# A change to a kernel

A Trainium2 kernel in raw Bass. Each change is traced through the code before it is run; then its result is given, and at the end why.

## The inputs

From the reference program:

~~~python
kernel_name = 'mk_decoder_preln_d4_seqx_r8_ba68d5'
~~~

The reference program's inputs, by name, type and shape:

~~~text
x: float32 [16, 256, 128]
ctx_1024: float32 [16, 64, 128]
mask_BxS2_bf0: bool [16, 64]
L0_attn_w_in: float32 [384, 128]
L0_attn_b_in: float32 [384]
L0_attn_w_out: float32 [128, 128]
L0_attn_b_out: float32 [128]
L0_xattn_Wq: float32 [16, 128, 8]
L0_xattn_bq: float32 [16, 8]
L0_xattn_Wk: float32 [16, 128, 8]
L0_xattn_bk: float32 [16, 8]
L0_xattn_Wv: float32 [16, 128, 8]
L0_xattn_bv: float32 [16, 8]
L0_xattn_Wo: float32 [128, 128]
L0_xattn_bo: float32 [128]
L0_ffn_gate_w: float32 [16, 128]
L0_ffn_Wg: float32 [16, 256, 128]
L0_ffn_Wu: float32 [16, 256, 128]
L0_ffn_Wd: float32 [16, 128, 256]
L0_ffn_Ws_g: float32 [256, 128]
L0_ffn_Ws_u: float32 [256, 128]
L0_ffn_Ws_d: float32 [128, 256]
L1_attn_Wq: float32 [128, 32]
L1_attn_Wk: float32 [128, 32]
L1_attn_Wvdown: float32 [128, 32]
L1_attn_Wvup: float32 [32, 128]
L1_xattn_Wq: float32 [128, 128]
L1_xattn_bq: float32 [128]
L1_xattn_Wkv: float32 [128, 256]
L1_xattn_bkv: float32 [256]
L1_xattn_Wout: float32 [128, 128]
L1_xattn_bout: float32 [128]
L1_ffn_w1: float32 [512, 128]
L1_ffn_b1: float32 [512]
L1_ffn_w2: float32 [128, 512]
L1_ffn_b2: float32 [128]
L2_attn_w_in: float32 [384, 128]
L2_attn_b_in: float32 [384]
L2_attn_w_out: float32 [128, 128]
L2_attn_b_out: float32 [128]
L2_xattn_ln_g: float32 [128]
L2_xattn_ln_b: float32 [128]
L2_xattn_cln_g: float32 [128]
L2_xattn_cln_b: float32 [128]
L2_xattn_Wq: float32 [128, 1024]
L2_xattn_Wkv: float32 [128, 128]
L2_xattn_Wo: float32 [1024, 128]
L2_xattn_Wff1: float32 [128, 1024]
L2_xattn_Wff2: float32 [512, 128]
L2_ffn_W1: float32 [8, 128, 512]
L2_ffn_b1: float32 [8, 512]
L2_ffn_W2: float32 [8, 512, 128]
L2_ffn_b2: float32 [8, 128]
L2_ffn_Wr: float32 [128, 8]
L2_ffn_br: float32 [8]
L3_attn_Wq: float32 [128, 128]
L3_attn_Wk: float32 [128, 128]
L3_attn_Wv: float32 [128, 128]
L3_attn_Wo: float32 [128, 128]
L3_attn_bo: float32 [128]
L3_xattn_Wq: float32 [128, 128]
L3_xattn_bq: float32 [128]
L3_xattn_Wk: float32 [128, 128]
L3_xattn_bk: float32 [128]
L3_xattn_Wv: float32 [128, 128]
L3_xattn_bv: float32 [128]
L3_xattn_Wp: float32 [128, 128]
L3_xattn_bp: float32 [128]
L3_xattn_scale: float32 [1]
L3_ffn_W: float32 [128, 128]
L3_ffn_Wp: float32 [32, 128]
L3_ffn_bp: float32 [32]
L3_ffn_sim: float32 [32, 4]
L3_ffn_temp: float32 [1]
L3_ffn_Wd0: float32 [1, 128]
L3_ffn_Wu0: float32 [128, 1]
L3_ffn_Wd1: float32 [2, 128]
L3_ffn_Wu1: float32 [128, 2]
L3_ffn_Wd2: float32 [4, 128]
L3_ffn_Wu2: float32 [128, 4]
L3_ffn_Wd3: float32 [8, 128]
L3_ffn_Wu3: float32 [128, 8]
~~~

## The kernel

This version passes the check below. Parts that the changes do not touch are left out, as marked.

~~~python
from contextlib import ExitStack
import concourse.bass as bass
from concourse import mybir
F32 = mybir.dt.float32
F16 = mybir.dt.float16
BF16 = mybir.dt.bfloat16
U8 = mybir.dt.uint8
ACT = mybir.ActivationFunctionType
ALU = mybir.AluOpType
X = mybir.AxisListType.X
P = 128
BATCH, SEQ, D = 16, 256, 128
# ... lines 13 to 15 left out
TILES = SEQ // P
BANK = 512
HEADS, HD = 16, 8
QUADS, SLOTS = 4, 4
EXPERTS, CAP, EXP_F = 16, 32, 256
MOE, MOE_H, MOE_C = 8, 512, 4
# ... lines 22 to 28 left out
MHA = {
    "L0a": dict(nq=64, nk=64, ctx=False),
    "L0x": dict(nq=SEQ, nk=KEYS, ctx=True),
    "L1x": dict(nq=SEQ, nk=KEYS, ctx=True),
    "L2a": dict(nq=SEQ, nk=SEQ, ctx=False),
    "L3a": dict(nq=SEQ, nk=SEQ, ctx=False),
    "L3x": dict(nq=SEQ, nk=KEYS, ctx=True),
}
MHA_ORDER = list(MHA)
BIASED = ("L0a", "L0x", "L1x", "L2a", "L3x")
LAYERS = ["L0a", "L0x", "L0f", "L1a", "L1x", "L1f", "L2a", "L2x", "L2f", "L3a", "L3x", "L3f"]
GROUPS = {
    "base": [("ident", 128), ("lo_q", 1), ("lo_k", 1), ("slot", 1), ("part", 3), ("mask_qk", 64), ("mask_kq", 64),
             ("count", 32), ("spread", 512)],
    **{k: [("wq", 128), ("wk", 128), ("wv", 128), ("wo", 128), ("scale", 1)] for k in MHA},
# ... lines 44 to 58 left out
LOAD_ORDER = ["base", "L3x", "L3f", "L2a", "L0a", "L0x", "L0f", "L1a", "L1x", "L2x", "L2f", "L3a"]
def weight_columns():
    at, where, spans = 0, {}, {}
# ... lines 62 to 69 left out
    where, at = {}, 0
# ... lines 71 to 79 left out
        self.sem, self.value, self.reached = sem, {}, 0
# ... lines 81 to 85 left out
    def at(self, *key):
        return self.value[key]
    def hit(self, *key):
        self.reached += 1
        assert self.value[key] == self.reached, (key, self.value[key], self.reached)
        return 1
# ... lines 92 to 95 left out
def norm_vector(nc, dve, link, S, L):
    for t in range(TILES):
        ins = nc.vector.bn_stats(S.stats[:, t], S.x[:, t])
    link(ins)
    for t in range(TILES):
        ins = nc.vector.bn_aggr(S.mv[:, t], S.stats[:, t])
    link(ins)
    nc.vector.tensor_scalar(S.var[:], S.mv[:, 0:TILES, 1], EPS, None, ALU.add).then_inc(S.V.sem, S.V.hit(L, "var"))
    yield
    dve.wait_ge(S.G.sem, S.G.at(L, "rstd"))
    for t in range(TILES):
        ins = nc.vector.tensor_scalar(S.xn[:, t], S.x[:, t], S.mv[:, t, 0:1], S.rstd[:, t:t + 1],
                                      ALU.subtract, ALU.mult)
# ... lines 109 to 122 left out
        ins = nc.tensor.transpose(S.bank(2)[:, t * P:(t + 1) * P], S.xn[:, t], K.ident)
# ... lines 124 to 133 left out
def first_units(c):
    tiles = max(1, c["nq"] // P)
    blocks = [(t, g) for t in range(tiles) for g in range(QUADS)]
    per = min(BANK // c["nk"], len(blocks))
    return [(j, blocks[a:a + per]) for a in range(0, len(blocks), per) for j in range(SLOTS)]
def second_units(c):
    if c["nk"] == 64:
        return [(j, list(range(QUADS)), 0) for j in range(SLOTS)]
# ... lines 142 to 149 stand in the diff
    sets = u2 // max(1, c["nk"] // P)
# ... lines 151 to 157 stand in the diff
        + second_order(c, lambda u: ("s2", u), lambda n: ("pv", n)) + ["oT", "y"],
        gpsimd=["wide"])
def second_order(c, score, value):
    units, tiles = len(second_units(c)), max(1, c["nk"] // P)
    out = []
    for n in range(units // tiles):
        out += [score(n * tiles + k) for k in range(tiles)]
        if n:
            out.append(value(n - 1))
    return out + [value(units // tiles - 1)]
def project(nc, pe, K, S, L, before):
    c = MHA[L]
    T, V, A, W = S.T, S.V, S.A, K.w
    nq, nk, ps = c["nq"], c["nk"], S.ps
    kt = max(1, nk // P)
# ... lines 173 to 178 left out
    for name, w, part, act_in, n in (("q", wq, 0, S.xnT, nq), ("k", wk, 32, src, nk)):
        biased = L in BIASED or name == "k"
        for g in range(QUADS):
            out = ps[:, (0 if name == "q" else 2) * BANK + g * n:][:, 0:n]
            ins = nc.tensor.matmul(out, w[:, g * P:(g + 1) * P], act_in[:, 0:n], start=True, stop=not biased)
            if biased:
                ins = nc.tensor.matmul(out, rows[part:part + 3, g * P:(g + 1) * P], K.ones_bf[part:part + 3, 0:n],
# ... lines 186 to 190 left out
    pe.wait_ge(V.sem, V.at(L, "kop"))
    if nk == 64:
        for half in range(2):
            out = S.misc[64 * half:64 * half + 64, 0:64].rearrange("p (i c) -> p i c", i=2)
            cols = lambda a: a.rearrange("p (i b c) -> p b i c", i=2, b=2)[:, half]
            ins = nc.tensor.matmul(out, src[:, 0:64], cols(W(L, "wv")), start=True, stop=L not in BIASED)
            if L in BIASED:
                ins = nc.tensor.matmul(out, K.ones_bf[64:67, 0:64], cols(rows[64:67, 0:P]), start=False, stop=True)
    for k in range(kt) if nk > 64 else ():
        out = S.misc[:, k * P:(k + 1) * P]
        ins = nc.tensor.matmul(out, src[:, k * P:(k + 1) * P], W(L, "wv"), start=True, stop=L not in BIASED)
        if L in BIASED:
            ins = nc.tensor.matmul(out, K.ones_bf[64:67, 0:P], rows[64:67, 0:P], start=False, stop=True)
    ins.then_inc(T.sem, T.hit(L, "v"))
def output(nc, pe, K, S, L):
    c = MHA[L]
    T, V, A = S.T, S.V, S.A
    qt, mq, rows = max(1, c["nq"] // P), min(c["nq"], P), K.rows[L]
    yield
    yield
    pe.wait_ge(V.sem, V.at(L, "on"))
    for t in range(qt):
        ins = nc.tensor.transpose(S.bank(0)[:, t * P:t * P + mq], S.on[0:mq, t], K.ident[0:mq, 0:mq])
# ... lines 214 to 217 left out
    for t in range(qt):
        out = S.bank(1)[0:mq, t * P:(t + 1) * P]
        nc.tensor.matmul(out, S.oT[:, t * P:t * P + mq], K.w(L, "wo"), start=True, stop=False)
        ins = nc.tensor.matmul(out, K.ones_bf[64:67, 0:mq], rows[64:67, P:2 * P], start=False, stop=True)
# ... lines 222 to 224 left out
def high_parts(nc, act, S, L):
    c = MHA[L]
    T, V, A = S.T, S.V, S.A
    nq, nk = c["nq"], c["nk"]
    yield
    act.wait_ge(T.sem, T.at(L, "q"))
    nc.scalar.activation(S.hi[:, 0:4 * nq], S.ps[:, 0:4 * nq], ACT.Copy).then_inc(A.sem, A.hit(L, "qh"))
    act.wait_ge(T.sem, T.at(L, "k"))
    nc.scalar.activation(S.hi_k[:, 0:4 * nk], S.ps[:, 2 * BANK:2 * BANK + 4 * nk], ACT.Copy)\
# ... lines 234 to 236 left out
def operands(nc, dve, K, S, L):
    c = MHA[L]
    nq, nk = c["nq"], c["nk"]
    V, A = S.V, S.A
# ... lines 241 to 243 left out
    nc.vector.scalar_tensor_tensor(S.qop[:, 0:4 * nq], S.hi[:, 0:4 * nq], K.w("base", "lo_q"),
                                   S.ps[:, 0:4 * nq], ALU.mult, ALU.add).then_inc(V.sem, V.hit(L, "qop"))
    dve.wait_ge(A.sem, A.at(L, "kh"))
    nc.vector.scalar_tensor_tensor(S.kop[:, 0:4 * nk], S.hi_k[:, 0:4 * nk], K.w("base", "lo_k"),
                                   S.ps[:, 2 * BANK:2 * BANK + 4 * nk], ALU.mult, ALU.add)\
        .then_inc(V.sem, V.hit(L, "kop"))
    yield
def output_turned(nc, act, S, L):
    nq = MHA[L]["nq"]
# ... lines 253 to 256 left out
    nc.scalar.activation(S.oT[:, 0:nq], S.bank(0)[:, 0:nq], ACT.Copy).then_inc(S.A.sem, S.A.hit(L, "oTc"))
# ... lines 258 to 260 left out
def mha_tensor(nc, pe, K, S, L, before):
    c = MHA[L]
    T, V, A, W = S.T, S.V, S.A, K.w
    nq, nk, ps = c["nq"], c["nk"], S.ps
    qt, kt, mq, mk = max(1, nq // P), max(1, nk // P), min(nq, P), min(nk, P)
    src = S.ctxT if c["ctx"] else S.xnT
    yield from project(nc, pe, K, S, L, before)
    for u, (j, blocks) in enumerate(first_units(c)):
        bank, r = S.bank(u % 3), slice(32 * j, 32 * j + 32)
        if u >= 3:
            pe.wait_ge(V.sem, V.at(L, "max", u - 3))
        for n, (t, g) in enumerate(blocks):
            out = bank[0:mq, n * nk:(n + 1) * nk]
            ins = nc.tensor.matmul(out, S.qop[r, g * nq + t * P:][:, 0:mq], S.kop[r, g * nk:(g + 1) * nk],
                                   start=True, stop=L != "L1x")
            if L == "L1x":
                ins = nc.tensor.matmul(out, K.ones_bf[r.start:r.start + 1, 0:mq], S.mask_row[r.start:r.start + 1, :],
                                       start=False, stop=True)
        ins.then_inc(T.sem, T.hit(L, "s1", u))
        if u % 2 == 1:
            yield
    yield
    pe.wait_ge(V.sem, V.at(L, "negm"))
    for t in range(qt):
        for g in range(QUADS):
            ins = nc.tensor.transpose(S.misc_h[:, g * nq + t * P:][:, 0:mq], S.nm[0:mq, t, g], K.ident_h[0:mq, 0:mq])
# ... lines 287 to 293 stand in the diff
        if u < banks:
            pe.wait_ge(V.sem, V.at(L, "qmax"))
        elif L == "L0a":
            pe.wait_ge(V.sem, V.at(L, "masked", u - banks))
        else:
            pe.wait_ge(A.sem, A.at(L, "e", u - banks))
        for n, g in enumerate(groups):
            if nk == 64:
                out = bank[64 * (g % 2):64 * (g % 2) + 64, g // 2 * nq:(g // 2 + 1) * nq]
            else:
                out = bank[:, n * nq:(n + 1) * nq]
            ins = nc.tensor.matmul(out, S.kop[r, g * nk + k * P:][:, 0:mk], S.qop[r, g * nq:(g + 1) * nq],
                                   start=True, stop=True)
# ... lines 307 to 330 stand in the diff
            score(n * kt + k)
        if n:
            value(n - 1)
# ... lines 334 to 345 stand in the diff
        yield
    yield
    yield
    yield
    units = second_units(c)
    for u, (j, groups, k) in enumerate(units):
        cols = 2 * nq
        if L == "L0a":
            act.wait_ge(V.sem, V.at(L, "masked", u))
            scores = S.masked[:, u % 2, 0:cols]
        else:
            act.wait_ge(T.sem, T.at(L, "s2", u))
            scores = S.bank(u % banks)[:, 0:cols]
# ... lines 359 to 371 stand in the diff
def mha_vector(nc, dve, link, K, S, L, before):
    c = MHA[L]
    T, V, A = S.T, S.V, S.A
    nq, nk = c["nq"], c["nk"]
    qt, kt, mq, mk = max(1, nq // P), max(1, nk // P), min(nq, P), min(nk, P)
    yield from operands(nc, dve, K, S, L)
    dve.wait_ge(T.sem, T.at(L, "v"))
# ... lines 379 to 386 stand in the diff
        link(nc.vector.tensor_copy(parts[:, :, 0:HD], values))
        ins = nc.vector.tensor_tensor(parts[:, :, 9:9 + HD], values, parts[:, :, 0:HD], ALU.subtract)
    ins.then_inc(V.sem, V.hit(L, "vaug"))
    for u, (j, blocks) in enumerate(first_units(c)):
        dve.wait_ge(T.sem, T.at(L, "s1", u))
        n = len(blocks)
        scores = S.bank(u % 3)[0:mq, 0:n * nk].rearrange("p (n k) -> p n k", k=nk)
        if L == "L0a":
            if u >= 2:
                dve.wait_ge(V.sem, V.at(L, "max", u - 2))
            mask = K.w("base", "mask_qk")[0:mq].unsqueeze(1).to_broadcast([mq, n, nk])
            summed = S.masked[0:mq, u % 2, 0:n * nk].rearrange("p (n k) -> p n k", k=nk)
            nc.vector.tensor_tensor(summed, scores, mask, ALU.add).then_inc(V.sem, V.hit(L, "sum", u))
            dve.wait_ge(V.sem, V.at(L, "sum", u))
            scores = summed
        t0, g0 = blocks[0]
        if n <= QUADS:
            out = S.negm[0:mq, t0, g0:g0 + n, j]
        else:
            out = S.negm[0:mq, :, :, j]
            scores = scores.rearrange("p (t g) k -> p t g k", g=QUADS)
        nc.vector.tensor_reduce(out, scores, X, ALU.max, negate=True).then_inc(V.sem, V.hit(L, "max", u))
# ... lines 409 to 411 left out
    negm = S.negm[0:mq, 0:qt].rearrange("p t g j -> p (t g j)")
    high, rest = (S.nm[0:mq, 0:qt].rearrange("p t g (j s) -> p (t g j) s", s=32)[:, :, n] for n in (24, 25))
    link(nc.vector.tensor_scalar(high, negm, 1.0 / GUARD, None, ALU.mult))
    nc.vector.scalar_tensor_tensor(rest, negm, 1.0 / GUARD, high, ALU.mult, ALU.subtract)\
        .then_inc(V.sem, V.hit(L, "negm"))
    yield
    yield
    dve.wait_ge(T.sem, T.at(L, "mT"))
    nc.vector.tensor_tensor(S.qop[:, 0:4 * nq], S.misc_h[:, 0:4 * nq], S.qop[:, 0:4 * nq], ALU.add)\
        .then_inc(V.sem, V.hit(L, "qmax"))
    yield
    for u, (j, groups, k) in enumerate(second_units(c)):
        if L == "L0a":
            dve.wait_ge(T.sem, T.at(L, "s2", u))
            if u >= 2:
# ... lines 427 to 456 stand in the diff
    nc.vector.tensor_tensor(S.x[0:mq, 0:qt], S.bank(1)[0:mq, 0:qt * P].rearrange("p (t d) -> p t d", d=P),
                            S.x[0:mq, 0:qt], ALU.add).then_inc(V.sem, V.hit(L, "x"))
    yield
def l2a_plan():
    n = len(first_units(MHA["L2a"]))
    return dict(vector=["qop", "kop"] + [("max", u) for u in range(n)] + ["on", "x"],
                scalar=["qh", "kh"] + [("e", u) for u in range(n)] + ["oTc"],
                tensor=["q", "k", "v"] + [("s1", u) for u in range(n)] + ["oT", "y"], gpsimd=["wide"])
def l2a_tensor(nc, pe, K, S, L, before):
    T, V, A = S.T, S.V, S.A
    yield from project(nc, pe, K, S, L, before)
    for u, (j, blocks) in enumerate(first_units(MHA[L])):
# ... lines 469 to 471 left out
        for n, (t, g) in enumerate(blocks):
            ins = nc.tensor.matmul(S.bank(u % 3)[:, n * SEQ:(n + 1) * SEQ], S.qop[r, g * SEQ + t * P:][:, 0:P],
                                   S.kop[r, g * SEQ:(g + 1) * SEQ], start=True, stop=True)
# ... lines 475 to 478 left out
def l2a_scalar(nc, act, K, S, L, before):
    yield from high_parts(nc, act, S, L)
    for u, (j, blocks) in enumerate(first_units(MHA[L])):
        act.wait_ge(S.V.sem, S.V.at(L, "max", u))
        for n, (t, g) in enumerate(blocks):
            ins = nc.scalar.activation(S.e[:, u % 4, n * SEQ:(n + 1) * SEQ], S.bank(u % 3)[:, n * SEQ:(n + 1) * SEQ],
                                       ACT.Exp, bias=S.negm[:, t, g, j:j + 1], accum_out=S.den[:, t, 4 * g + j:][:, 0:1])
# ... lines 486 to 489 left out
def l2a_vector(nc, dve, link, K, S, L, before):
    T, V, A = S.T, S.V, S.A
    yield from operands(nc, dve, K, S, L)
    units = first_units(MHA[L])
    for u, (j, blocks) in enumerate(units):
        dve.wait_ge(T.sem, T.at(L, "s1", u))
        t, g = blocks[0]
        nc.vector.tensor_reduce(S.negm[:, t, g:g + 2, j], S.bank(u % 3).rearrange("p (n k) -> p n k", k=SEQ), X,
# ... lines 498 to 501 left out
    dve.wait_ge(A.sem, A.at(L, "e", len(units) - 1))
    link(nc.vector.reciprocal(S.rden[:], S.den[:]))
    link(nc.vector.tensor_tensor(S.rden[:], S.rden[:], S.den[:], ALU.mult))
    nc.vector.tensor_tensor(S.on[:].rearrange("p t (h d) -> p t h d", d=HD),
                            S.misc[:, 0:SEQ].rearrange("p (t h d) -> p t h d", t=TILES, d=HD),
                            S.rden[:].unsqueeze(3).to_broadcast([P, TILES, HEADS, HD]), ALU.mult)\
        .then_inc(V.sem, V.hit(L, "on"))
# ... lines 509 to 517 left out
def widen(nc, pool, K, S, L):
    for i, name in enumerate(("wq", "wk")):
        ins = nc.gpsimd.tensor_copy(
            S.wide[:, i * 512:(i + 1) * 512].rearrange("p (h r d) -> p h r d", r=4, d=HD)[:, :, 0:3],
            K.w(L, name).rearrange("p (h d) -> p h d", d=HD).unsqueeze(2).to_broadcast([P, HEADS, 3, HD]))
# ... lines 523 to 528 left out
def mha_gpsimd(nc, pool, K, S, L, before):
# ... lines 530 to 532 left out
    for _ in range(11 + len(first_units(c)) // 2 + len(second_units(c)) // max(1, c["nk"] // P)):
        yield
L1A_PLAN = dict(tensor=["qk", "v", "s", "pT", "y"], scalar=["qkc", "e", "pTc"], vector=["vc", "max", "x"], gpsimd=[])
def l1a_tensor(nc, pe, K, S, L, before):
    T, V, A, W = S.T, S.V, S.A, K.w
# ... lines 538 to 543 left out
        ins = nc.tensor.matmul(S.bank(1)[:, t * P:(t + 1) * P], S.xnT[:, t * P:(t + 1) * P], K.wv_1a[:],
                               start=True, stop=True)
# ... lines 546 to 550 left out
        ins = nc.tensor.matmul(S.bank(0)[:, t * SEQ:(t + 1) * SEQ], S.ef[0:32, 1024 + t * P:1024 + (t + 1) * P],
                               S.ef[0:32, 1024 + SEQ:1024 + 2 * SEQ], start=True, stop=True)
# ... lines 553 to 565 left out
    for t in range(TILES):
        for k in range(TILES):
            ins = nc.tensor.matmul(S.misc[:, t * P:(t + 1) * P], S.scratch[:, 1024 + k * SEQ + t * P:][:, 0:P],
# ... lines 569 to 572 left out
def l1a_scalar(nc, act, K, S, L, before):
    T, V, A = S.T, S.V, S.A
# ... lines 575 to 580 left out
    for t in range(TILES):
        ins = nc.scalar.activation(S.scratch[:, 512 + t * SEQ:512 + (t + 1) * SEQ],
                                   S.scratch[:, t * SEQ:(t + 1) * SEQ], ACT.Exp, bias=S.small[:, t:t + 1],
# ... lines 584 to 591 left out
def l1a_vector(nc, dve, link, K, S, L, before):
    T, V, A = S.T, S.V, S.A
# ... lines 594 to 598 left out
    z, zero, masked = S.ef[:, 0:512], S.ef[:, 512:1024], S.scratch[:, 0:512]
    dve.wait_ge(T.sem, T.at(L, "s"))
    link(nc.vector.scalar_tensor_tensor(z, S.bank(0), 32.0 ** -0.5, K.causal[:], ALU.mult, ALU.mult))
    link(nc.vector.tensor_scalar(zero, z, 0.0, LOWEST, ALU.is_equal, ALU.mult))
    link(nc.vector.tensor_tensor(masked, z, zero, ALU.add))
    nc.vector.tensor_reduce(S.small[:, 0:2], masked.rearrange("p (t k) -> p t k", t=TILES), X, ALU.max, negate=True)\
# ... lines 605 to 608 left out
    link(nc.vector.reciprocal(S.small[:, 4:6], S.small[:, 2:4]))
# ... lines 610 to 612 left out
    for t in range(TILES):
        ins = nc.vector.scalar_tensor_tensor(S.x[:, t], S.misc[:, t * P:(t + 1) * P], S.small[:, 4 + t:5 + t],
                                             S.x[:, t], ALU.mult, ALU.add)
# ... lines 616 to 624 left out
def l0f_tensor(nc, pe, K, S, L, before):
    T, V, A, W = S.T, S.V, S.A, K.w
    K.loaded(pe, L)
    pe.wait_ge(A.sem, A.at(before, "xnT"))
    for t in range(TILES):
        ins = nc.tensor.matmul(S.misc[:, t * EXPERTS:(t + 1) * EXPERTS], S.xnT[:, t * P:(t + 1) * P], W(L, "gate"),
# ... lines 631 to 636 left out
        ins = nc.tensor.transpose(S.bank(0)[0:EXPERTS, t * P:(t + 1) * P], S.score[:, t], K.ident)
# ... lines 638 to 642 left out
        ins = nc.tensor.transpose(S.bank(1)[:, t * EXPERTS:(t + 1) * EXPERTS], S.selT[0:EXPERTS, t * P:(t + 1) * P],
                                  K.ident[0:EXPERTS, 0:EXPERTS])
# ... lines 645 to 653 left out
        ins = nc.tensor.matmul(S.bank(0)[0:EXPERTS, 0:SEQ], S.sel_bf[:, k], K.upto[:, k], start=k == 0,
                               stop=k == TILES - 1)
# ... lines 656 to 658 left out
    pe.wait_ge(V.sem, V.at(L, "P"))
    for t in range(TILES):
        ins = nc.tensor.matmul(S.bank(1), S.xn[:, t], S.ef[:, t * 512:(t + 1) * 512], start=t == 0,
                               stop=t == TILES - 1)
    ins.then_inc(T.sem, T.hit(L, "xt"))
    for c in range(4):
        ins = nc.tensor.matmul(S.ps[:, 1024 + c * SEQ:1024 + (c + 1) * SEQ], W("base", "spread")[0:EXPERTS, c * P:(c + 1) * P],
                               S.sT[0:EXPERTS], start=True, stop=True)
# ... lines 667 to 672 left out
        ins = nc.tensor.matmul(S.ps[:, c * SEQ:(c + 1) * SEQ], K.spread_bf[0:EXPERTS, c * P:(c + 1) * P],
                               S.rmT[0:EXPERTS], start=True, stop=True)
# ... lines 675 to 691 left out
        ins = nc.tensor.matmul(S.bank(3)[:, f * SEQ:(f + 1) * SEQ], W(L, "sg")[:, f * P:(f + 1) * P], S.xnT[:],
                               start=True, stop=True)
# ... lines 694 to 706 left out
        ins = nc.tensor.matmul(S.bank(0)[:, f * SEQ:(f + 1) * SEQ], W(L, "su")[:, f * P:(f + 1) * P], S.xnT[:],
                               start=True, stop=True)
# ... lines 709 to 724 left out
def l0f_scalar(nc, act, K, S, L, before):
    T, V, A = S.T, S.V, S.A
# ... lines 727 to 729 left out
    nc.scalar.activation(S.score[:], S.dist[:], ACT.Exp).then_inc(A.sem, A.hit(L, "ex"))
# ... lines 731 to 739 left out
    nc.scalar.activation(S.scratch[:, 1024:2048], S.ps[:, 1024:2048], ACT.Copy).then_inc(A.sem, A.hit(L, "sbc"))
# ... lines 741 to 744 left out
    nc.scalar.activation(S.scratch[:, 1024:2048], S.ps[:, 1024:2048], ACT.Gelu).then_inc(A.sem, A.hit(L, "gl"))
# ... lines 746 to 756 left out
    T, V, A = S.T, S.V, S.A
# ... lines 758 to 778 left out
        link(nc.vector.match_replace(out=S.work[0:EXPERTS, 1 - n % 2], in_to_replace=S.best[0:EXPERTS],
                                     in_values=S.work[0:EXPERTS, n % 2], imm_value=-1.0))
# ... lines 781 to 797 left out
        ins = nc.vector.tensor_tensor(
            S.ef[:, t * 512:(t + 1) * 512].rearrange("p (e s) -> p e s", s=CAP),
            K.w("base", "count").unsqueeze(1).to_broadcast([P, EXPERTS, CAP]),
            S.rank[:, t].unsqueeze(2).to_broadcast([P, EXPERTS, CAP]), ALU.is_equal)
    ins.then_inc(V.sem, V.hit(L, "P"))
# ... lines 803 to 835 left out
    T, V, A = S.T, S.V, S.A
# ... lines 837 to 839 left out
        ins = nc.tensor.matmul(S.ps[:, c * SEQ:(c + 1) * SEQ], K.w1q[:, c * P:(c + 1) * P], S.hi_bf[:, 0:SEQ],
                               start=True, stop=True)
# ... lines 842 to 851 left out
        ins = nc.tensor.matmul(out, K.ones_bf[0:1, 0:P], K.b2q[0:1], start=False, stop=True)
# ... lines 853 to 855 left out
def l1f_scalar(nc, act, K, S, L, before):
    T, V, A = S.T, S.V, S.A
    yield
    yield
    for n in range(2):
        act.wait_ge(T.sem, T.at(L, "up%d" % n))
        for c in (2 * n, 2 * n + 1):
            ins = nc.scalar.activation(S.scratch[:, c * SEQ:(c + 1) * SEQ], S.ps[:, c * SEQ:(c + 1) * SEQ], ACT.Relu,
                                       bias=K.b1q[:, c:c + 1], scale=1.0 / 64)
# ... lines 865 to 867 left out
def l1f_vector(nc, dve, link, K, S, L, before):
    T, V, A = S.T, S.V, S.A
# ... lines 870 to 876 left out
    for n in range(2):
        dve.wait_ge(A.sem, A.at(L, "r%d" % n))
        part = slice(n * 512, (n + 1) * 512)
# ... lines 880 to 887 left out
        ins = nc.vector.scalar_tensor_tensor(S.x[:, t], S.misc[:, t * P:(t + 1) * P], 1.0 / 1024, S.x[:, t],
                                             ALU.mult, ALU.add)
# ... lines 890 to 907 left out
def l2x_tensor(nc, pe, K, S, L, before):
    T, V, A, W = S.T, S.V, S.A, K.w
# ... lines 910 to 936 left out
    for u in range(4):
        t, half = u // 2, u % 2
        r = slice(64 * half, 64 * half + 64)
        pe.wait_ge(A.sem, A.at(L, "qc", 1))
        if u == 0:
            pe.wait_ge(V.sem, V.at(L, "vaug"))
# ... lines 943 to 951 left out
    pe.wait_ge(V.sem, V.at(L, "negm"))
    for t in range(TILES):
        ins = nc.tensor.transpose(S.misc_bf[:, t * P:(t + 1) * P], S.nm2[:, t].rearrange("p j s -> p (j s)"),
                                  K.ident_bf)
# ... lines 956 to 963 left out
        for half in range(2):
# ... lines 965 to 973 left out
    for t in range(TILES):
# ... lines 975 to 985 left out
        pe.wait_ge(V.sem, V.at(L, "on", 3 * t + 2))
# ... lines 987 to 1014 left out
def l2x_scalar(nc, act, K, S, L, before):
    T, V, A, W = S.T, S.V, S.A, K.w
# ... lines 1017 to 1025 left out
    nc.scalar.activation(S.kT[:], S.misc[:, 0:KEYS], ACT.Copy).then_inc(A.sem, A.hit(L, "kc"))
# ... lines 1027 to 1037 left out
    for u in range(4):
        act.wait_ge(T.sem, T.at(L, "s2", u))
        nc.scalar.activation(S.e[:, u], S.bank(u % 3), ACT.Exp, scale=64.0 ** -0.5).then_inc(A.sem, A.hit(L, "e", u))
        if u % 2:
            yield
    for t in range(TILES):
# ... lines 1044 to 1046 left out
        nc.scalar.activation(S.oT2_all(t), S.ps[:, 0:1024], ACT.Copy).then_inc(A.sem, A.hit(L, "oT%d" % t))
# ... lines 1048 to 1056 left out
def l2x_vector(nc, dve, link, K, S, L, before):
    T, V, A = S.T, S.V, S.A
# ... lines 1059 to 1065 left out
    nc.vector.tensor_scalar(S.var3[:], S.mv[:, :, 1], EPS, None, ALU.add).then_inc(V.sem, V.hit(L, "var2"))
# ... lines 1067 to 1071 left out
    nc.vector.tensor_scalar(S.cn[0:KEYS], S.ctx[0:KEYS], S.mv[0:KEYS, 2, 0:1], S.rstd3[0:KEYS, 2:3],
                            ALU.subtract, ALU.mult).then_inc(V.sem, V.hit(L, "xn2"))
# ... lines 1074 to 1078 left out
    nc.vector.tensor_copy(S.vpair[64:128, 65:129], S.bank(0)[64:128, 0:64]).then_inc(V.sem, V.hit(L, "vaug"))
# ... lines 1080 to 1089 left out
    nc.vector.tensor_tensor(S.nm2[:, :, :, 8:16], S.negm2[:], S.nm2[:, :, :, 0:8], ALU.subtract)\
        .then_inc(V.sem, V.hit(L, "negm"))
    for _ in range(5):
        yield
    for t in range(TILES):
        yield
        for n, (a0, a1) in enumerate(PAIR_BANKS):
# ... lines 1097 to 1100 left out
            nc.vector.tensor_tensor(
                S.scratch[:, t * 1024 + a0 * P:t * 1024 + a1 * P].rearrange("p (h d) -> p h d", d=64), o[:, :, 0:64],
                S.small[:, 0:m].unsqueeze(2).to_broadcast([P, m, 64]), ALU.mult).then_inc(V.sem, V.hit(L, "on", 3 * t + n))
            dve.wait_ge(V.sem, V.at(L, "on", 3 * t + n))
# ... lines 1105 to 1122 left out
def l2f_tensor(nc, pe, K, S, L, before):
    T, V, A, W = S.T, S.V, S.A, K.w
# ... lines 1125 to 1130 left out
        ins = nc.tensor.matmul(out, K.ones_bf[96:99, 0:P], rows[96:99, 0:MOE], start=False, stop=True)
    ins.then_inc(T.sem, T.hit(L, "lg"))
    yield
    def down(e):
# ... lines 1135 to 1139 left out
        part = 32 * (e // 4)
# ... lines 1141 to 1165 left out
def l2f_scalar(nc, act, K, S, L, before):
    T, V, A, W = S.T, S.V, S.A, K.w
    act.wait_ge(V.sem, V.at(L, "d"))
    nc.scalar.activation(S.gate[:], S.gate_d[:], ACT.Exp).then_inc(A.sem, A.hit(L, "ex"))
    yield
    for e in range(MOE):
        for i in range(2):
# ... lines 1173 to 1176 left out
            for c in range(2):
                ins = nc.scalar.activation(S.scratch[:, (e % 2) * 1024 + (2 * i + c) * SEQ:][:, 0:SEQ],
                                           S.bank(n % 3)[:, c * SEQ:(c + 1) * SEQ], ACT.Gelu,
                                           bias=W(L, "b1")[:, e * MOE_C + 2 * i + c:][:, 0:1])
# ... lines 1181 to 1186 left out
    T, V, A = S.T, S.V, S.A
# ... lines 1188 to 1190 left out
        ins = nc.vector.max(S.best8[:, t], S.logit[:, t])
# ... lines 1192 to 1221 left out
def l3f_gpsimd(nc, pool, K, S, L, before):
# ... lines 1223 to 1225 left out
    nc.gpsimd.tensor_tensor(S.small[:, 2:4], S.small[:, 0:2], K.half[:], ALU.pow).then_inc(S.G.sem, S.G.hit(L, "nrm"))
    for _ in range(8):
        yield
def l3f_tensor(nc, pe, K, S, L, before):
    T, V, A, W = S.T, S.V, S.A, K.w
# ... lines 1231 to 1238 left out
    for t in range(TILES):
# ... lines 1240 to 1243 left out
        ins = nc.tensor.matmul(S.misc[:, 15 * t:15 * t + 15], S.xnT[:, tok], W(L, "down"), start=True, stop=True)
# ... lines 1245 to 1249 left out
        ins = nc.tensor.transpose(S.bank(0)[0:15, t * P:(t + 1) * P], S.scratch[:, 1024 + 15 * t:1024 + 15 * t + 15],
                                  K.ident)
# ... lines 1252 to 1258 left out
        ins = nc.tensor.matmul(S.bank(1)[:, tok], S.scratch[0:15, 512 + t * P:][:, 0:P], W(L, "up")[0:15],
                               start=False, stop=True)
# ... lines 1261 to 1263 left out
def l3f_scalar(nc, act, K, S, L, before):
    T, V, A, W = S.T, S.V, S.A, K.w
    yield
    act.wait_ge(T.sem, T.at(L, "pj"))
    nc.scalar.activation(S.scratch[0:32, 0:SEQ], S.bank(0)[0:32, 0:SEQ], ACT.Identity, bias=W(L, "bp")[0:32])\
# ... lines 1269 to 1272 left out
    nc.scalar.activation(S.top4[:, 1], S.top4[:, 0], ACT.Exp).then_inc(A.sem, A.hit(L, "ex"))
# ... lines 1274 to 1279 left out
def l3f_vector(nc, dve, link, K, S, L, before):
    T, V, A = S.T, S.V, S.A
# ... lines 1282 to 1295 left out
    link(nc.vector.reciprocal(S.small[:, 6:8], S.small[:, 4:6]))
    link(nc.vector.tensor_tensor(lg, raw[:, :, 0:4], S.small[:, 6:8].unsqueeze(2).to_broadcast([P, 2, 4]), ALU.mult))
    link(nc.vector.tensor_tensor(lg, lg, K.route[:].unsqueeze(1).to_broadcast([P, 2, 4]), ALU.mult))
    link(nc.vector.tensor_reduce(S.small[:, 8:10], lg, X, ALU.max, negate=True))
    nc.vector.tensor_tensor(lg, lg, S.small[:, 8:10].unsqueeze(2).to_broadcast([P, 2, 4]), ALU.add)\
# ... lines 1301 to 1303 left out
    first, seen = S.top4[:, 3], S.small[:, 10:12].unsqueeze(2)
# ... lines 1305 to 1312 left out
    link(nc.vector.tensor_reduce(S.small[:, 12:14], ex, X, ALU.add))
    link(nc.vector.reciprocal(S.small[:, 14:16], S.small[:, 12:14]))
    link(nc.vector.tensor_tensor(first, first, ex, ALU.mult))
    link(nc.vector.tensor_tensor(first, first, S.small[:, 14:16].unsqueeze(2).to_broadcast([P, 2, 4]), ALU.mult))
    z = S.misc[:, 0:30].rearrange("p (t r) -> p t r", t=TILES)
    zs = S.scratch[:, 1024:1054].rearrange("p (t r) -> p t r", t=TILES)
    at = 0
    for e, r in enumerate(RANKS):
        ins = nc.vector.tensor_tensor(zs[:, :, at:at + r], z[:, :, at:at + r],
                                      first[:, :, e:e + 1].to_broadcast([P, 2, r]), ALU.mult)
# ... lines 1323 to 1342 left out
def decoder(nc, x, ctx, ctx_t, mask_row, mask_col, weights, raw, sel2, upto, causal, out):
    where, spans, columns = weight_columns()
    with ExitStack() as stack:
        def sb(name, shape, dt=F32):
            return stack.enter_context(nc.sbuf_tensor(name, shape, dt))
        def sem(name):
            return stack.enter_context(nc.semaphore(name))
# ... lines 1350 to 1353 left out
        K.causal = sb("causal", [P, TILES * SEQ], BF16)
# ... lines 1355 to 1357 left out
        K.ident_h = sb("ident_h", [P, P], F16)
# ... lines 1359 to 1362 left out
        K.half = sb("half", [P, 2])
# ... lines 1364 to 1386 left out
        for n in range(STREAMS):
            S = Stream()
            def tile(name, shape, dt=F32):
                return sb("%s_%d" % (name, n), shape, dt)
            S.x = x_sb[:, n]
            S.xn, S.xnT = tile("xn", [P, TILES, P]), tile("xnT", [P, SEQ])
            ops = tile("operands", [P, 2048], F16)
            S.qop, S.kop = ops[:, 0:1024], ops[:, 1024:2048]
            S.kop_bf = ops[:, 1024:2048].bitcast(BF16)
            ops32 = ops[:, :].bitcast(F32)
            S.wide = tile("wide", [P, 1024])
            S.e = tile("e", [P, 4, 512])
            S.ef = S.e[:, :, :].rearrange("p a b -> p (a b)")
            S.scratch = tile("scratch", [P, 2048])
# ... lines 1401 to 1413 stand in the diff
            S.rden, S.den = tile("rden", [P, TILES, HEADS]), tile("den", [P, TILES, HEADS])
            S.ctx, S.ctxT = tile("ctx", [KEYS, P]), tile("ctxT", [P, KEYS])
            S.cn, S.cnT, S.kT = tile("cn", [KEYS, P]), tile("cnT", [P, KEYS]), tile("kT", [P, KEYS])
            S.vpair = tile("vpair", [P, 130])
            S.mask_row_u8, S.mask_col_u8 = tile("mask_row_u8", [P, KEYS], U8), tile("mask_col_u8", [P, 1], U8)
            S.mask_row, S.mask_col = tile("mask_row", [P, KEYS], BF16), tile("mask_col", [P, 1])
            S.stats, S.mv = tile("stats", [P, 3, 6]), tile("mv", [P, 3, 2])
            S.var, S.rstd, S.var3, S.rstd3 = (tile("var", [P, 2]), tile("rstd", [P, 2]), tile("var3", [P, 3]),
# ... lines 1422 to 1431 left out
            S.ps = stack.enter_context(nc.psum_tensor("ps_%d" % n, [P, 4 * BANK], F32))
            S.bank = lambda i, ps=S.ps: ps[:, i * BANK:(i + 1) * BANK]
            S.misc = S.bank(3)
            S.misc_bf, S.misc_h = S.misc.bitcast(BF16), S.misc.bitcast(F16)
# ... lines 1436 to 1453 left out
        setup(nc, K, streams, w, weights_sb, spans, weights_loaded, weights, raw, (sel2, upto, causal), consts_loaded,
              setup_chain, setup_tensor, setup_scalar, setup_done, pool_ready, first_inputs)
        steps = {}
        def run(kind, eng, link=None):
# ... lines 1458 to 1498 left out
        with nc.Fori(0, ROUNDS) as r:
            with nc.Block() as block:
                @block.sync
                def _(sp):
                    for n, S in enumerate(streams):
# ... lines 1504 to 1507 left out
                    for n, S in enumerate(streams):
# ... lines 1509 to 1524 left out
                    def link(ins):
                        links[0] += 1
                        ins.then_inc(chain, 1)
                        dve.wait_ge(chain, links[0])
# ... lines 1529 to 1537 left out
def setup(nc, K, streams, w, weights_sb, spans, weights_loaded, weights, raw, consts, consts_loaded,
# ... lines 1539 to 1542 left out
        at, n = raw_at[key]
        return streams[at // RAW_HALF].scratch[:, at % RAW_HALF:at % RAW_HALF + n]
    with nc.Block() as block:
        @block.sync
        def _(sp):
            for g in LOAD_ORDER:
                a, b = spans[g]
                sp.dma_start(weights_sb[:, a:b], weights[:, a:b]).then_inc(weights_loaded[g], 16)
                if g == "base":
                    for dst, src in zip((K.sel2, K.upto, K.causal), consts):
                        sp.dma_start(dst[:], src).then_inc(consts_loaded, 16)
                    for n, S in enumerate(streams):
# ... lines 1555 to 1558 left out
        def _(pool):
            nc.gpsimd.memset(K.neg_half[:], -0.5)
            nc.gpsimd.memset(K.neg_half3[:], -0.5)
            nc.gpsimd.memset(K.half[:], 0.5)
            nc.gpsimd.memset(K.half4[:], 0.5).then_inc(pool_ready, 1)
            for S in streams:
# ... lines 1565 to 1567 left out
                nc.gpsimd.memset(S.vaug[:, :, :, HD], 1.0)
                nc.gpsimd.memset(S.vaug[:, :, :, 2 * HD + 1], 0.0)
# ... lines 1570 to 1585 left out
        def _(act):
            K.loaded(act, "L3f")
            act.wait_ge(setup_chain, 2 + 6 * STREAMS)
            nc.scalar.activation(K.route_scale[:], K.temp_cut[:], ACT.Exp).then_inc(setup_scalar, 1)
        @block.vector
        def _(dve):
            links = [0]
            def link(ins):
                links[0] += 1
                ins.then_inc(setup_chain, 1)
                dve.wait_ge(setup_chain, links[0])
            for g in early:
                K.loaded(dve, g)
            link(nc.vector.memset(K.ones[:], 1.0))
# ... lines 1600 to 1606 stand in the diff
            link(nc.vector.tensor_scalar(K.temp_cut[:], w("L3f", "temp"), HOTTEST, None, ALU.min))
            link(nc.vector.tensor_tensor(K.sim2[0:32], w("L3f", "sim")[0:32], w("L3f", "sim")[0:32], ALU.mult))
            dve.wait_ge(setup_tensor, 2)
            nc.vector.tensor_copy(K.tmp[:, 0:4], streams[0].bank(1)[:, 0:4]).then_inc(setup_done, 1)
            dve.wait_ge(setup_done, 2)
            link(nc.vector.tensor_scalar(K.tmp[:, 0:4], K.tmp[:, 4:8], 1e-12, None, ALU.max))
            link(nc.vector.reciprocal(K.tmp[:, 4:8], K.tmp[:, 0:4]))
            dve.wait_ge(setup_scalar, 1)
            link(nc.vector.tensor_scalar(K.route[:], K.tmp[:, 4:8], K.route_scale[:, 0:1], None, ALU.mult))
            link(nc.vector.tensor_copy(K.wv_1a[:], streams[0].bank(0)[:, 0:P]))
            link(nc.vector.tensor_scalar(w("L3x", "wq"), w("L3x", "wq"), w("L3x", "scale"), None, ALU.mult))
            dve.wait_ge(consts_loaded, 16 * (3 + STREAMS))
            for a in (w("L2a", "wq"), raw_sb("L2a", "rows")[0:3, 0:P]):
                link(nc.vector.tensor_scalar(a, a, HD ** -0.5, None, ALU.mult))
            link(nc.vector.tensor_scalar(raw_sb("L3x", "rows")[0:3, 0:P], raw_sb("L3x", "rows")[0:3, 0:P],
                                         w("L3x", "scale")[0:3], None, ALU.mult))
            for L in (*MHA, "L2f"):
                src = raw_sb(L, "rows")
                n = src.shape[1]
                part, rest, total = (streams[0].ef[:, i * 512:i * 512 + n] for i in range(3))
                bf = streams[1].ef[:, 0:256].bitcast(BF16)[:, 0:n]
                link(nc.vector.tensor_copy(rest, src))
                for i in range(3):
                    link(nc.vector.tensor_copy(bf, rest))
                    link(nc.vector.tensor_copy(part, bf))
                    link(nc.vector.tensor_tensor(rest, rest, part, ALU.subtract))
                    if i == 0:
                        link(nc.vector.tensor_scalar(total, part, w("base", "part")[:, 0:1], None, ALU.mult))
                    else:
                        link(nc.vector.scalar_tensor_tensor(total, part, w("base", "part")[:, i:i + 1], total,
                                                            ALU.mult, ALU.add))
# ... lines 1638 to 1640 left out
                for p in (0, 32):
                    copies = K.rows[L][p:p + 3].rearrange("p (h r d) -> p h r d", r=4, d=HD)
                    link(nc.vector.memset(copies[:, :, 3], 0.0))
                    link(nc.vector.tensor_copy(
                        copies[:, :, 0:3], total[p:p + 3, 0:P].rearrange("p (h d) -> p h d", d=HD).unsqueeze(2)
                        .to_broadcast([3, HEADS, 3, HD])))
                link(nc.vector.memset(copies[0:1, :, 3, 0:2], GUARD))
                link(nc.vector.tensor_copy(K.rows[L][64:67, 0:256], total[64:67]))
            for src, dst, n, part, factor in (("w1", K.w1q, 512, P, 1.0), ("w2", K.w2q, 512, P, 1.0),
                                              ("b1", K.b1q, 4, P, 0.25), ("b2", K.b2q, P, 1, 16.0)):
                a, b = streams[0].ef[0:part, 0:n], streams[0].ef[0:part, 1024:1024 + n]
                link(nc.vector.tensor_scalar(a, raw_sb("L1f", src)[0:part], 64.0, 127.0, ALU.mult, ALU.min))
                link(nc.vector.tensor_scalar(b, a, -128.0, ROUND, ALU.max, ALU.add))
                link(nc.vector.tensor_scalar(dst[0:part], b, -ROUND, factor, ALU.add, ALU.mult))
# ... lines 1655 to 1658 left out
def packed_weights(v, np):
# ... lines 1660 to 1664 left out
        to, at = (out, where[group, name]) if (group, name) in where else (raw, raw_at[group, name])
        to[row:row + a.shape[0], at[0] + col:at[0] + col + a.shape[1]] = a
    put("base", "ident", np.eye(P))
    rep = (np.arange(P) // HD) % 4
# ... lines 1669 to 1674 left out
    for n in range(3):
        put("base", "part", (np.arange(P) % 32 == n)[:, None], col=n)
    put("base", "count", np.tile(np.arange(1, CAP + 1), (P, 1)))
    cols = np.arange(512)
    put("base", "spread", np.arange(EXPERTS)[:, None] == (cols // CAP)[None, :])
    def mha(L, wq, wk, wv, wo, bq=None, bk=None, bv=None, bo=None):
# ... lines 1681 to 1686 left out
    mha("L0a", w[0:P].T, w[P:2 * P].T, w[2 * P:].T, v["L0_attn_w_out"].T, b[0:P], b[P:2 * P], b[2 * P:], v["L0_attn_b_out"])
# ... lines 1688 to 1693 left out
    w = v["L2_attn_w_in"].reshape(HEADS, 3, HD, P).transpose(1, 3, 0, 2).reshape(3, P, P)
    b = v["L2_attn_b_in"].reshape(HEADS, 3, HD).transpose(1, 0, 2).reshape(3, P)
    mha("L2a", w[0], w[1], w[2], v["L2_attn_w_out"].T, b[0], b[1], b[2], v["L2_attn_b_out"])
    mha("L3a", v["L3_attn_Wq"].T, v["L3_attn_Wk"].T, v["L3_attn_Wv"].T, v["L3_attn_Wo"].T, bo=v["L3_attn_bo"])
    mha("L3x", v["L3_xattn_Wq"].T, v["L3_xattn_Wk"].T, v["L3_xattn_Wv"].T, v["L3_xattn_Wp"].T, v["L3_xattn_bq"],
        v["L3_xattn_bk"], v["L3_xattn_bv"], v["L3_xattn_bp"])
    put("L3x", "scale", np.broadcast_to(v["L3_xattn_scale"], (P, 1)))
# ... lines 1701 to 1739 left out
    at = 0
    for e, r in enumerate(RANKS):
# ... lines 1742 to 1745 left out
def kernel(**inputs):
# ... lines 1747 to 1754 left out
    mask = v["mask_BxS2_bf0"]
    part = _np.arange(P)
    sel2 = _np.zeros((P, 8, 64), _ml.bfloat16)
    for a in range(8):
        sel2[(part % 64 == a) | (part % 64 == 8 + a), a] = 1
    upto = (_np.arange(SEQ).reshape(TILES, P).T[:, :, None] <= _np.arange(SEQ)).astype(_ml.bfloat16)
    order = _np.array([4 * i + r for r in range(4) for i in range(64)])
    causal = (order.reshape(TILES, P).T[:, :, None] >= order).astype(_ml.bfloat16).reshape(P, TILES * SEQ)
    weights, raw = packed_weights(v, _np)
    arrays = {
        "x": x, "ctx": ctx, "ctx_t": ctx.transpose(0, 2, 1), "mask_row": _np.broadcast_to(mask[:, None], (BATCH, P, KEYS)),
        "mask_col": _np.concatenate([mask, mask], 1)[:, :, None], "weights": weights, "raw": raw, "sel2": sel2, "upto": upto,
        "causal": causal,
# ... lines 1768 to 1778 left out
~~~

## The check

Each version is built for the chip and then run in the instruction-level simulator with its race detector on. The run must end, and the outputs must be finite and agree with the reference within bounds. A version can fail by a data race, a semaphore race, a deadlock, NaN or inf, wrong values, a read of memory that it has not written, or a refusal by the build. The simulator fills memory that was never written with NaN and refuses most reads of bytes that still belong to an earlier tile.

## Change 1, to the kernel above

~~~diff
--- before.py
+++ after.py
@@ -142,8 +142,7 @@
     per = min(BANK // c["nq"], QUADS)
     return [(j, list(range(a, a + per)), k) for a in range(0, QUADS, per) for j in range(SLOTS)
             for k in range(max(1, c["nk"] // P))]
-def second_banks(c):
-    return 3 if c["nk"] == 64 else 2
+SECOND_BANKS = 2
 def mha_plan(L):
     c = MHA[L]
     u1, u2 = len(first_units(c)), len(second_units(c))
@@ -151,7 +150,7 @@
     causal = L == "L0a"
     masked1 = [("sum", u) if part == 0 else ("max", u) for u in range(u1) for part in ((0, 1) if causal else (1,))]
     return dict(
-        vector=["qop", "kop", "vaug"] + masked1 + ["negm", "qmax"] + [("masked", u) for u in range(u2) if causal] + [("rest", u) for u in range(u2) if c["nk"] > 64]
+        vector=["qop", "kop", "vaug"] + masked1 + ["negm", "qmax"] + [k for u in range(u2) for k in ([("masked", u)] if causal else []) + [("rest", u)]]
         + ["on", "x"],
         scalar=["qh", "kh"] + [("e", u) for u in range(u2)] + ["oTc"],
         tensor=["q", "k", "v"] + [("s1", u) for u in range(u1)] + ["mT"]
@@ -287,7 +286,7 @@
     ins.then_inc(T.sem, T.hit(L, "mT"))
     yield
     yield
-    units, banks = second_units(c), second_banks(c)
+    units, banks = second_units(c), SECOND_BANKS
     def score(u):
         j, groups, k = units[u]
         bank, r = S.bank(u % banks), slice(32 * j, 32 * j + 32)
@@ -307,24 +306,21 @@
         ins.then_inc(T.sem, T.hit(L, "s2", u))
     def value(n):
         j, groups, _ = units[n * kt]
-        if nk == 64:
-            pe.wait_ge(A.sem, A.at(L, "e", n))
-            for i in range(2):
-                for t in range(qt):
-                    out = S.misc[0:mq, t * 144 + (8 * i + j) * 9:][:, 0:72].rearrange("p (b d) -> p b d", b=2)
-                    ins = nc.tensor.matmul(out[:, :, 0:9], S.e[:, n % 4, i * nq + t * P:][:, 0:mq],
-                                           S.vstack[:, 4 * i + j].rearrange("p (b d) -> p b d", b=2),
-                                           start=True, stop=True)
-        else:
-            pe.wait_ge(V.sem, V.at(L, "rest", n * kt + kt - 1))
-            for i, g in enumerate(groups):
-                for t in range(qt):
-                    out = S.ps[:, (2 + t) * BANK + (4 * g + j) * 18:][:, 0:18]
-                    for k in range(kt):
-                        for part in range(2):
-                            e = S.e_pair[:, (n * kt + k) % 4, part, i * nq + t * P:][:, 0:P]
-                            ins = nc.tensor.matmul(out, e, S.vaug[:, k, 4 * g + j], start=k == 0 and part == 0,
-                                                   stop=k == kt - 1 and part == 1)
+        pe.wait_ge(V.sem, V.at(L, "rest", n * kt + kt - 1))
+        for i in range(2):
+            for t in range(qt):
+                if nk == 64:
+                    out = S.ps[0:mq, (2 + t) * BANK + (8 * i + j) * 18:][:, 0:144]\
+                        .rearrange("p (b d) -> p b d", b=2)[:, :, 0:18]
+                else:
+                    out = S.ps[:, (2 + t) * BANK + (4 * groups[i] + j) * 18:][:, 0:18]
+                for k in range(kt):
+                    values = (S.vstack[:, 4 * i + j].rearrange("p (b d) -> p b d", b=2) if nk == 64
+                              else S.vaug[:, k, 4 * groups[i] + j])
+                    for part in range(2):
+                        e = S.e_pair[:, (n * kt + k) % 4, part, i * nq + t * P:][:, 0:mq]
+                        ins = nc.tensor.matmul(out, e, values, start=k == 0 and part == 0,
+                                               stop=k == kt - 1 and part == 1)
         ins.then_inc(T.sem, T.hit(L, "pv", n))
     for n in range(len(units) // kt):
         for k in range(kt):
@@ -334,12 +330,15 @@
         yield
     value(len(units) // kt - 1)
     yield from output(nc, pe, K, S, L)
+def whole(S, L, u, cols):
+    at = 256 if L == "L0a" else 0
+    return S.masked[:, u % 2, at:at + cols]
 def mha_scalar(nc, act, K, S, L, before):
     c = MHA[L]
     T, V, A = S.T, S.V, S.A
     nq, nk = c["nq"], c["nk"]
     kt = max(1, nk // P)
-    banks = second_banks(c)
+    banks = SECOND_BANKS
     scale = 1.0 if L == "L3x" else HD ** -0.5
     yield from high_parts(nc, act, S, L)
     for u in range(1, len(first_units(c)), 2):
@@ -359,13 +358,11 @@
         if u >= 4:
             act.wait_ge(T.sem, T.at(L, "pv", (u - 4) // kt))
         bias = S.mask_col[:, 0:1] if L == "L1x" else 0.0
-        out = S.e[:, u % 4, 0:cols]
-        if nk > 64:
-            nc.scalar.activation(S.e_pair[:, u % 4, 0], scores, ACT.Exp, scale=scale)
-            out = S.whole[:, u % 2]
-            if u >= 2:
-                act.wait_ge(V.sem, V.at(L, "rest", u - 2))
-        nc.scalar.activation(out, scores, ACT.Exp, bias=bias, scale=scale).then_inc(A.sem, A.hit(L, "e", u))
+        nc.scalar.activation(S.e_pair[:, u % 4, 0, 0:cols], scores, ACT.Exp, bias=bias, scale=scale)
+        if u >= 2:
+            act.wait_ge(V.sem, V.at(L, "rest", u - 2))
+        nc.scalar.activation(whole(S, L, u, cols), scores, ACT.Exp, bias=bias, scale=scale)\
+            .then_inc(A.sem, A.hit(L, "e", u))
         if k == kt - 1:
             yield
     yield from output_turned(nc, act, S, L)
@@ -379,8 +376,10 @@
     if nk == 64:
         for half in range(2):
             r = slice(64 * half, 64 * half + 64)
-            ins = nc.vector.tensor_copy(S.vstack[r, :, 9 * half:9 * half + HD],
-                                        S.misc[r, 0:64].rearrange("p (n d) -> p n d", d=HD))
+            values = S.misc[r, 0:64].rearrange("p (n d) -> p n d", d=HD)
+            high, rest = (S.vstack[r, :, at:at + HD] for at in (18 * half, 18 * half + 9))
+            link(nc.vector.tensor_copy(high, values))
+            ins = nc.vector.tensor_tensor(rest, values, high, ALU.subtract)
     else:
         values = S.misc[:, 0:kt * P].rearrange("p (k d) -> p k d", d=HD)
         parts = S.vaug[:].rearrange("p k h d -> p (k h) d")
@@ -427,30 +426,27 @@
                 dve.wait_ge(A.sem, A.at(L, "e", u - 2))
             mask = K.w("base", "mask_kq").unsqueeze(1).to_broadcast([P, 2, nq])
             nc.vector.tensor_tensor(S.masked[:, u % 2, 0:2 * nq].rearrange("p (n q) -> p n q", q=nq),
-                                    S.bank(u % 3)[:, 0:2 * nq].rearrange("p (n q) -> p n q", q=nq), mask, ALU.add)\
+                                    S.bank(u % SECOND_BANKS)[:, 0:2 * nq].rearrange("p (n q) -> p n q", q=nq), mask, ALU.add)\
                 .then_inc(V.sem, V.hit(L, "masked", u))
-        if nk > 64:
-            dve.wait_ge(A.sem, A.at(L, "e", u))
-            nc.vector.tensor_tensor(S.e_pair[:, u % 4, 1], S.whole[:, u % 2], S.e_pair[:, u % 4, 0], ALU.subtract)\
-                .then_inc(V.sem, V.hit(L, "rest", u))
+        dve.wait_ge(A.sem, A.at(L, "e", u))
+        nc.vector.tensor_tensor(S.e_pair[:, u % 4, 1, 0:2 * nq], whole(S, L, u, 2 * nq),
+                                S.e_pair[:, u % 4, 0, 0:2 * nq], ALU.subtract).then_inc(V.sem, V.hit(L, "rest", u))
         if k == kt - 1:
             yield
     yield
     dve.wait_ge(T.sem, T.at(L, "pv", len(second_units(c)) // kt - 1))
     on = S.on[0:mq, 0:qt].rearrange("p t (h d) -> p t h d", d=HD)
-    if nk > 64:
-        o = S.ps[:, 2 * BANK:4 * BANK].rearrange("p (t c) -> p t c", t=2)[:, :, 0:18 * HEADS]\
-            .rearrange("p t (h d) -> p t h d", d=18)
-        link(nc.vector.tensor_scalar(S.rden[:], o[:, :, :, HD], 1e-8, None, ALU.add))
-        link(nc.vector.reciprocal(S.rden[:], S.rden[:]))
-        link(nc.vector.tensor_copy(on, o[:, :, :, 9:9 + HD]))
-        link(nc.vector.tensor_tensor(on, o[:, :, :, 0:HD], on, ALU.add))
-        o = on
-    else:
-        o = S.misc[0:mq, 0:qt * 144].rearrange("p (t h d) -> p t h d", t=qt, d=9)
-        link(nc.vector.reciprocal(S.rden[0:mq, 0:qt], o[:, :, :, HD]))
-    nc.vector.tensor_tensor(on, o[:, :, :, 0:HD], S.rden[0:mq, 0:qt].unsqueeze(3).to_broadcast([mq, qt, HEADS, HD]),
-                            ALU.mult).then_inc(V.sem, V.hit(L, "on"))
+    o = S.ps[0:mq, 2 * BANK:4 * BANK].rearrange("p (t c) -> p t c", t=2)[:, 0:qt, 0:18 * HEADS]\
+        .rearrange("p t (h d) -> p t h d", d=18)
+    den, rden = o[:, :, :, HD], S.rden[0:mq, 0:qt]
+    if L == "L3a":
+        link(nc.vector.tensor_scalar(rden, den, 1e-8, None, ALU.add))
+        den = rden
+    link(nc.vector.reciprocal(rden, den))
+    link(nc.vector.tensor_copy(on, o[:, :, :, 9:9 + HD]))
+    link(nc.vector.tensor_tensor(on, o[:, :, :, 0:HD], on, ALU.add))
+    nc.vector.tensor_tensor(on, on, rden.unsqueeze(3).to_broadcast([mq, qt, HEADS, HD]), ALU.mult)\
+        .then_inc(V.sem, V.hit(L, "on"))
     for _ in range(4):
         yield
     dve.wait_ge(T.sem, T.at(L, "y"))
@@ -1401,13 +1397,12 @@
             S.hi, S.hi_bf = S.scratch[:, 1536:2048].bitcast(F16), S.scratch[:, 1536:2048].bitcast(BF16)
             S.hi_k = S.scratch[:, 1024:1536].bitcast(F16)
             S.masked = S.scratch[:, 0:1024].rearrange("p (a b) -> p a b", a=2)
-            S.whole = S.masked
             S.e_pair = S.ef.bitcast(F16).rearrange("p (u h n) -> p u h n", u=4, h=2)
             S.on, S.oT = tile("on", [P, TILES, P]), tile("oT", [P, SEQ])
             S.xn2, S.xn2T = S.on, S.oT
             S.oT2_all = lambda t, a=ops32, b=S.ef: (a, b)[t][:, 0:1024]
             S.oT2 = lambda t, i, f=S.oT2_all: f(t)[:, i * P:(i + 1) * P]
-            S.vaug, S.vstack = tile("vaug", [P, TILES, HEADS, 2 * (HD + 1)], F16), tile("vstack", [P, HEADS // 2, 2 * (HD + 1)])
+            S.vaug, S.vstack = tile("vaug", [P, TILES, HEADS, 2 * (HD + 1)], F16), tile("vstack", [P, HEADS // 2, 4 * (HD + 1)], F16)
             S.negm, S.negm2 = tile("negm", [P, TILES, QUADS, SLOTS]), tile("negm2", [P, TILES, 2, 8])
             S.nm, S.nm2 = tile("nm", [P, TILES, QUADS, P], F16), tile("nm2", [P, TILES, 2, 64], BF16)
             S.nmT = tile("nmT", [P, SEQ], BF16)
@@ -1600,7 +1595,7 @@
             for S in streams:
                 link(nc.vector.memset(S.vstack[:], 0.0))
                 for half in range(2):
-                    link(nc.vector.memset(S.vstack[64 * half:64 * half + 64, :, 9 * half + HD:9 * half + HD + 1], 1.0))
+                    link(nc.vector.memset(S.vstack[64 * half:64 * half + 64, :, 18 * half + HD:18 * half + HD + 1], 1.0))
                 link(nc.vector.memset(S.vpair[:], 0.0))
                 link(nc.vector.memset(S.vpair[0:64, 64:65], 1.0))
                 link(nc.vector.memset(S.vpair[64:128, 129:130], 1.0))
~~~

### Trace

1. The diff in order.
   - `second_banks(c)` becomes `SECOND_BANKS = 2`, so score banks for nk=64 drop from three to two.
   - `mha_plan`: `("rest", u)` is listed for every layer, interleaved with `("masked", u)`.
   - `mha_tensor`: `value` has one path, with pv written into banks 2+t, 18 columns a head, from `e_pair` and `vstack`/`vaug`.
   - `whole(S, L, u, cols)` replaces `S.whole`, at offset 256 for L0a.
   - `mha_scalar`: two Exp activations for every layer, both with `bias`.
   - `mha_vector`: `vstack` is filled with high and rest; `rest` runs on all layers; the final normalisation is shared, with 1e-8 only for L3a.
   - `vstack` becomes F16 with 36 columns, and the ones memset moves to 18*half+8.

2. Size and initial contents of `vstack`. Before, it was 8*18*4 = 576 bytes a partition; now it is 8*36*2 = 576. There is no growth. `memset(S.vstack[:], 0.0)` writes all 36 columns; ones go to column 8 on rows 0-63 and column 26 on rows 64-127. The layer writes columns 0-7 and 9-16 (half 0), 18-25 and 27-34 (half 1). Columns 17 and 35 and the off-diagonal blocks stay zero, so no byte is read unwritten.

3. Is the head order right? `project` splits columns as `(i b c)` with c=32, so misc row half b holds n = 4*i + j, which `S.vstack[:, 4 * i + j]` selects. The score puts group g at partitions 64*(g%2) and columns (g//2)*nq, so i=g//2 and b=g%2. Head 4g+j = 8i+4b+j, column (8i+j)*18 + 72b. `out` starts at (8i+j)*18 and splits 144 into two blocks of 72, keeping 18 of each. The last case, i=1 j=3, gives 198 to 342, inside the 512-column bank even for t=1. The `rhs` is [128, 2, 18] and the output [mq, 2, 18]. Shapes and indices match the reader's `(h d)` with d=18.

4. Accumulation flags. For kt=1, part 0 has start and part 1 stop; the next group in that bank opens only after. The Trainium skill's page on PSUM says a first matmul clears bits over the bank but not data, so finished groups keep their sums. For L3a, `groups` has per = 512//256 = 2 entries, so `range(2)` equals the old enumeration, and k=0..1 by part=0..1 is unchanged.

5. Could pv collide with other users of banks 2 and 3? Bank 2 earlier holds K projections (read before `kop`) and first-unit scores (read before the last `max`). Bank 3 holds V (read before `vaug`) and then `misc_h` (read by `qmax`). value(0) waits `rest` 0, which follows all of those on the vector semaphore. Second scores are confined to banks 0 and 1 through `u % banks`, and the masked add uses `u % SECOND_BANKS`, the same bank. With three score banks kept there would be an overlap in bank 2; with two there is none. The vector engine reads banks 2 and 3 only after the last `pv`, and `output` uses banks 0 and 1 after `on`. Every sharing is ordered.

6. Score bank reuse at u=2: L0a waits `masked` 0, others wait `e` 0. `e` 0 is incremented by the second activation, so both reads of the bank are finished. u=3 is the same with index 1. This closes.

7. Counter order. In L0a the vector loop hits `masked` u and then `rest` u; the plan flattens exactly that pair per u. Other layers list `rest` alone. `hit` would assert otherwise, and it does not on this order.

8. Can the waits cycle? For nk=64 there are four units. PE order: s2 0, s2 1, pv 0, s2 2, pv 1, s2 3, pv 2, pv 3. Vector u=0: masked 0 needs s2 0; rest 0 needs e 0; e 0 needs masked 0, which is earlier on the same queue. pv 0 needs rest 0, and s2 1 is already issued. u=2: masked 2 needs e 0; ACT needs rest 0; s2 2 needs masked 0. u=3: rest 3 needs e 3, then pv 3. `u >= 4` never occurs. Across the two streams, the new vector wait on e u sits in step u, and PE asks for rest n-1 one step later; the yields in these loops are untouched, the same spacing L3a has with kt=2. Part of the step driver is left out, but the printed order holds no cycle.

9. Scratch overlap in L0a. `masked` has two rows of 512. First units there hold 4 blocks of 64, so columns 0:256; second masked scores take 0:128; `whole` takes 256:384. Masked 2 overwrites slot 0 after `e` 0, when both activations have read it. The write of `whole` 2 waits `rest` 0. For L0x, L1x and L3x, cols = 512 and `whole` fills scratch 0:1024, while `hi` and `hi_k` live at 1024:2048. Earlier layers' use of that scratch (L1a's `masked` and exponentials, for instance) ends before their `x`, which this layer's norm follows. No unordered access appears.

10. `e_pair` is f16 [4, 2, 512] over 2048 fp32 columns. ACT writes part 0 for cols, the vector engine part 1 for 2*nq = cols, and the matmul reads i*nq + t*128 for mq columns: L0a at most 64+64 = 128, L0x at most 256+128+128 = 512. Every column read is written. `rest` waits for the second activation, and the skill calls ACT strict FIFO, so part 0 precedes it.

11. The `vaug` hunk: `link` waits for `high` before `rest` reads it. `values` is the only PSUM input; `high` is SBUF and the output f16 SBUF, on the same start partition. The last `rest` carries the `vaug` increment behind the earlier half in a FIFO queue. Closed.

12. Final normalisation. `den` is a PSUM view [mq, qt, 16] and feeds `reciprocal` directly, one PSUM input. `on` gets columns 9..16, then adds columns 0..7, then multiplies by `rden`; each predecessor is linked. L0a uses [64, 1, 16, 8]. The denominator is column 8, high plus rest times one; column 17 is zero.

13. Values: could f16 overflow? The maximum was folded into `qop`, so exponents are near or below zero. L1x needs `bias` on both activations, and has it; otherwise masked keys could give a high part without the mask. The high/rest split keeps about 22 bits, absolute loss near 2^-25 against a denominator of at least about one. The split of V does likewise.

14. Weighing: no fault survives. The riskiest new access is pv into bank 2 for nk=64, closed by `pe.wait_ge(V.sem, V.at(L, "rest", n * kt + kt - 1))` together with `SECOND_BANKS = 2`. Remaining doubt lies in left-out lines, such as another reader of `S.whole`. The forecast is a pass.

Verdict before the run: it passes the check (chance of passing: 90 in 100).

### Result

The version passed the check.

## Why change 1 passed

A near version failed with a data race:

~~~text
PsumBankConflict: PSUM bank conflict (core 0): PE WRITE(ps_0) and the earlier DVE READ(ps_0) both use PSUM bank 2, partitions 0-31, and nothing orders them: the earlier instruction is DVE instruction #208 and engine PE is only synchronized with DVE instructions through #207.
Prior Instruction I-4271 : DVE TensorTensor wait:S[scalar_done_0]>=4 out=[dt.float32@scratch_0_set:[[2048, 128], [1, 128]]] in=[dt.float32@ps_0_set+1024:[[2048, 128], [1, 128]], dt.float32@weights_sb_set+198:[[29341, 128], [0, 2], [1, 64]]] op=AluOpType.add  update:S[vector_done_0]++1
[cut]
~~~

From that version to this one:

~~~diff
--- before.py
+++ after.py
@@ -427,5 +427,5 @@
             mask = K.w("base", "mask_kq").unsqueeze(1).to_broadcast([P, 2, nq])
             nc.vector.tensor_tensor(S.masked[:, u % 2, 0:2 * nq].rearrange("p (n q) -> p n q", q=nq),
-                                    S.bank(u % 3)[:, 0:2 * nq].rearrange("p (n q) -> p n q", q=nq), mask, ALU.add)\
+                                    S.bank(u % SECOND_BANKS)[:, 0:2 * nq].rearrange("p (n q) -> p n q", q=nq), mask, ALU.add)\
                 .then_inc(V.sem, V.hit(L, "masked", u))
         dve.wait_ge(A.sem, A.at(L, "e", u))
~~~

The easiest place to break is PSUM bank 2. In the passing kernel before the change, nk=64 scores rotated over banks 0 to 2, and pv went to `S.misc`, bank 3. Now pv goes to `(2 + t) * BANK`, so the second scores must stay in banks 0 and 1. PE, ACT and DVE each index the bank separately; DVE's index is `S.bank(u % SECOND_BANKS)` in the L0a masked add.

The near version kept `S.bank(u % 3)` there. At u=2 it reads bank 2, although PE put that score in bank 0. The message shows that read: a DVE TensorTensor add from `ps_0` at offset 1024, broadcasting a 64-column mask over 2.

The PE writer's line is cut. It is likely pv 1: it waits for `rest` 1, which directly precedes `masked` 2 on DVE, matching synchronization through #207 against read #208. With the right index, the masked add reads only banks 0 and 1. s2 2 waits for `masked` 0, and s2 3 for `masked` 1.

The deciding rule, from the Trainium skill and the message alike, is that two engines may not use one bank and quadrant unordered. By the code, the near version would also have added the mask to the wrong data; no output values of it are shown.

On a chip. No chip run of this version is shown, and a pass in the simulator leaves that open.

The trace in hindsight. The forecast was right. Step 5 decided it: it matched the masked add's bank to PE's and named bank 2 as the place an overlap would appear; step 14 ranked the same access as riskiest. Recounted: 576 bytes on both sides in step 2, columns 198 to 342 in step 3, and the four-unit PE order in step 8. Step 8 leaned on the left-out step driver, and step 9 on left-out lines for earlier scratch use. The pass settles those for the simulator, along with step 14's doubt about another reader of `S.whole`.

To carry over. When a change moves matmul output into a PSUM bank that a rotation used, check that every engine's own index expression for that rotation, including one in a single layer's branch, has the new modulus.
